# A change to a kernel

A Trainium2 kernel in raw Bass. Each change is traced through the code before it is run; then its result is given, and at the end why.

## The inputs

From the reference program:

~~~python
kernel_name = 'mk_decoder_preln_d1_seqx_r4_3ad1a2'
~~~

The reference program's inputs, by name, type and shape:

~~~text
x: float32 [4, 1024, 256]
ctx_1024: float32 [4, 77, 256]
mask_BxSxS2_ik1: int32 [4, 1024, 77]
L0_attn_Wq: float32 [256, 256]
L0_attn_bq: float32 [256]
L0_attn_Wk: float32 [256, 64]
L0_attn_bk: float32 [64]
L0_attn_Wv: float32 [256, 64]
L0_attn_bv: float32 [64]
L0_attn_Wo: float32 [256, 256]
L0_attn_bo: float32 [256]
L0_xattn_Wq: float32 [16, 256, 64]
L0_xattn_Wk: float32 [16, 256, 64]
L0_xattn_Wv: float32 [16, 256, 64]
L0_xattn_Wo: float32 [1024, 256]
L0_ffn_ln_scale: float32 [256]
L0_ffn_ln_bias: float32 [256]
L0_ffn_gate_w: float32 [8, 256]
L0_ffn_Wg: float32 [8, 256, 512]
L0_ffn_Wu: float32 [8, 256, 512]
L0_ffn_Wd: float32 [8, 512, 256]
L0_ffn_sWg: float32 [256, 512]
L0_ffn_sWu: float32 [256, 512]
L0_ffn_sWd: float32 [512, 256]
~~~

## The kernel

This version passes the check below. Parts that the changes do not touch are left out, as marked.

~~~python
import math
import concourse.bass as bass
from concourse import mybir
from contextlib import ExitStack
F32 = mybir.dt.float32
F32R = mybir.dt.float32r
BF16 = mybir.dt.bfloat16
I32 = mybir.dt.int32
U32 = mybir.dt.uint32
ALU = mybir.AluOpType
ACT = mybir.ActivationFunctionType
AX = mybir.AxisListType
P = 128
D = 256
# ... lines 15 to 18 left out
NT = B * TB
PRODUCTS = [(0, 0), (0, 1), (1, 0)]
# ... lines 21 to 28 left out
NE = 8
TOP = 2
NTM = (TOP * B * S + NE * (P - 1)) // P
# ... lines 32 to 37 left out
HALF = 512
# ... lines 39 to 45 left out
def at(i, per, plus):
    return i * per + plus
def peeled(i, below):
    return isinstance(i, int) and i < below
def staggered(eng, n, lags, step):
    depth = max(lags) + 1
    low = depth + 1 + (depth + 1) % 2
    for s in range(low):
        step(lambda lag, s=s: (s - lag, (s - lag) % 2) if 0 <= s - lag < n else None)
    if low < n:
        with eng.Fori(low // 2, n // 2) as j:
            for e in range(2):
                step(lambda lag, j=j, e=e: (j * 2 + (e - lag), (e - lag) % 2))
    for s in range(n, n + depth - 1):
        step(lambda lag, s=s: (s - lag, (s - lag) % 2) if 0 <= s - lag < n else None)
# ... lines 61 to 73 left out
    X, ident, VA, q_parts, k_parts = T["X"], T["ident"], T["VA"], T["q_parts"], T["k_parts"]
    with ExitStack() as ctx:
        def sb(name, shape, dt=F32):
            return ctx.enter_context(nc.sbuf_tensor(name, shape, dt))
        def sem(name):
            return ctx.enter_context(nc.semaphore(name))
# ... lines 80 to 92 left out
        psT = ctx.enter_context(nc.psum_tensor("psT", [P, 2, HALF], F32))
# ... lines 94 to 112 left out
        stored = [sem("stored_even"), sem("stored_odd")]
# ... lines 114 to 116 left out
        block = ctx.enter_context(nc.Block())
# ... lines 118 to 155 left out
            def step(quad):
                if t := quad(0):
                    i, e = t
                    pool.wait_ge(veps_done, at(i, 1, 1))
                    pool.tensor_tensor(rstd[:, e, :], var_eps[:, e, :], neg_half[:, :], ALU.pow).then_inc(rstd_done, 1)
                    pool.wait_ge(rstd_done, at(i, 1, 1))
                    if isinstance(i, int) and i in (1, 2):
                        top = (i - 1) * ROWS
                        pool.memset(T["KS"].bitcast(F32)[top + 2 * HD:top + ROWS, :, :], 1.0).then_inc(consts, 1)
                        pool.wait_ge(consts, 5 + i)
# ... lines 166 to 291 left out
        def sb(name, shape, dt=F32):
            return ctx.enter_context(nc.sbuf_tensor(name, shape, dt))
        def sem(name):
            return ctx.enter_context(nc.semaphore(name))
# ... lines 296 to 317 left out
        exp_done = sem("exp_done")
# ... lines 319 to 321 left out
        block = ctx.enter_context(nc.Block())
# ... lines 323 to 335 left out
            def load(i, slot):
                if not (isinstance(i, int) and i < SLOTS):
                    sp.wait_ge(pv_done, count(i, NC, -NC * (SLOTS - 1)))
                load_group(sp, T, i, slot)
# ... lines 340 to 488 left out
EARLY_TILES = 24
# ... lines 490 to 500 left out
    X, OU, ident = T["X"], T["OU"], T["ident"]
    with ExitStack() as ctx:
        def sb(name, shape, dt=F32):
            return ctx.enter_context(nc.sbuf_tensor(name, shape, dt))
        def sem(name):
            return ctx.enter_context(nc.semaphore(name))
# ... lines 507 to 513 left out
        psU = ctx.enter_context(nc.psum_tensor("psU", [P, 2, HALF], F32))
        psY = ctx.enter_context(nc.psum_tensor("psY", [P, 2, HALF], F32))
        w_in = sem("so_w_in")
# ... lines 517 to 523 left out
        y_done = sem("so_y_done")
        x_added = sem("so_x_added")
        block = ctx.enter_context(nc.Block())
        @block.sync
        def _(sp):
            sp.dma_start(wo[:, :, :], T["Wo"].rearrange("(k p) n -> p k n", p=P)).then_inc(w_in, 16)
            sp.dma_start(bo[:, :], T["bo"].rearrange("(a n) -> a n", a=1).to_broadcast([P, D])).then_inc(w_in, 16)
            def load(i, e):
                if not peeled(i, 2):
                    sp.wait_ge(rows_done, at(i, 1, -1))
                sp.dma_start(OT[:, e, :, :], OU[:, :, bass.ds(i * P, P)]).then_inc(sums_in[e], 16)
            load(0, 0)
            load(1, 1)
            with sp.Fori(1, NT // 2) as j:
                load(j * 2, 0)
                load(j * 2 + 1, 1)
            for e in range(2):
                sp.wait_ge(sums_in[e], 16 * (NT // 2))
        @block.gpsimd
        def _(pool):
            pool.wait_ge(w_in, 32)
            with pool.Fori(0, NT) as i:
                pool.tensor_tensor(X[:, i, :], X[:, i, :], bo[:, :], ALU.add).then_inc(bias_added, 1)
                pool.wait_ge(bias_added, at(i, 1, 1))
# ... lines 548 to 598 left out
        def _(act):
            def copy(i, e):
                act.wait_ge(turned, at(i, 1, 1))
                if not peeled(i, 2):
                    act.wait_ge(y_done, at(i, 1, -1))
                act.activation(ONT[:, e, :, :], psU[:, e, 0:D].rearrange("p (k n) -> p k n", k=KD), ACT.Copy).then_inc(turned_in, 1)
            copy(0, 0)
            copy(1, 1)
            with act.Fori(1, NT // 2) as j:
                copy(j * 2, 0)
                copy(j * 2 + 1, 1)
def phase_context(nc, T):
    ident, MX, VO, mx_kept, mx_in = T["ident"], T["MX"], T["VO"], T["mx_kept"], T["mx_in"]
    ORDER = [2, 3, 0, 1]
    with ExitStack() as ctx:
        def sb(name, shape, dt=F32):
            return ctx.enter_context(nc.sbuf_tensor(name, shape, dt))
        def sem(name):
            return ctx.enter_context(nc.semaphore(name))
# ... lines 618 to 625 left out
        psT = ctx.enter_context(nc.psum_tensor("psTc", [P, 1, HALF], F32))
# ... lines 627 to 639 left out
        block = ctx.enter_context(nc.Block())
# ... lines 641 to 673 left out
        def _(pool):
            pool.memset(VZ[:, :, :], 0.0).then_inc(cleared, 1)
# ... lines 676 to 786 left out
def phase_cross(nc, T):
    X, XF, LG, ident, MX, VO = T["X"], T["XF"], T["LG"], T["ident"], T["MX"], T["VO"]
    mx_kept, mx_in = T["mx_kept"], T["mx_in"]
    with ExitStack() as ctx:
        def sb(name, shape, dt=F32):
            return ctx.enter_context(nc.sbuf_tensor(name, shape, dt))
        def sem(name):
            return ctx.enter_context(nc.semaphore(name))
# ... lines 795 to 820 left out
        psY = ctx.enter_context(nc.psum_tensor("psYx", [P, 1, HALF], F32))
        L_LN, L_XT, L_S, L_SM, L_E, L_Y, L_XF, L_XR, L_RT, L_LM, L_LG = LAGS = range(11)
# ... lines 823 to 827 left out
        w_in = sem("n_w_in")
        shared_in, shared_high, shared_low, kept = sem("x_shared_in"), sem("x_shared_high"), sem("x_shared_low"), sem("x_kept")
# ... lines 830 to 846 left out
        exp_done = sem("x_exp_done")
# ... lines 848 to 851 left out
        y_done, y_in = sem("x_y_done"), sem("x_y_in")
        block = ctx.enter_context(nc.Block())
# ... lines 854 to 858 left out
        def _(sp):
# ... lines 860 to 864 left out
            def load(i):
                if i >= 2:
                    sp.wait_ge(s_in, 3 * (i - 2) + 3)
                sp.dma_start(mask[:, i % 2, :], mk[i, :, :]).then_inc(mask_in[i % 2], 16)
# ... lines 869 to 872 left out
            def keep(i):
                sp.wait_ge(xf_done, i + 1)
                sp.dma_start(T["xf_rows"][i * P:(i + 1) * P, :], XF[:, i, :]).then_inc(kept, 16)
                if i >= EARLY_TILES:
                    sp.dma_start(T["acc"][i * P:(i + 1) * P, :], X[:, i, :]).then_inc(kept, 16)
# ... lines 878 to 890 left out
        def _(pool):
            pool.memset(neg_half[:, :], -0.5).then_inc(const, 1)
# ... lines 893 to 902 stand in the diff
                    if not peeled(i, 2):
                        pool.wait_ge(exp_done, at(i, XH, -XH))
# ... lines 905 to 907 left out
                if t := tile(L_LN):
                    i, e = t
# ... lines 910 to 915 stand in the diff
                        pool.wait_ge(n_veps_done[n], at(i, 1, 1))
                        pool.tensor_tensor(n_rstd[:, n, e:e + 1], n_var_eps[:, n, e:e + 1], neg_half[:, :], ALU.pow).then_inc(n_rstd_done[n], 1)
                        pool.wait_ge(n_rstd_done[n], at(i, 1, 1))
            staggered(pool, NT, LAGS, step)
        @block.tensor
        def _(pe):
            def step(tile):
                def scores(banks):
                    if t := tile(L_S):
# ... lines 925 to 927 left out
                        for n in banks:
                            first, heads = SBANKS[n]
# ... lines 930 to 991 left out
        def _(dve):
# ... lines 993 to 1008 left out
            def add_eps(n, t):
                i, e = t
                _, _, source, source_done, out, done = norm(n, e)
                dve.wait_ge(source_done, at(i, 1, 1))
                dve.tensor_scalar(out, source[:, 1:2], LN_EPS, None, ALU.add).then_inc(done, 1)
            def step(tile):
# ... lines 1015 to 1085 left out
                if t := tile(L_LN):
# ... lines 1087 to 1090 left out
                    dve.tensor_scalar(xn[:, e, :], X[:, i, :], mean_var[:, e, 0:1], rstd[:, e:e + 1],
                                      ALU.subtract, ALU.mult).then_inc(xn_done, 1)
                if t := tile(L_XF):
                    aggregate(1, t)
                    add_eps(1, t)
# ... lines 1096 to 1104 stand in the diff
                        i, e = t
                        act.wait_ge(neg_done, at(i, 1, 1))
                        if heads[0] == 0 and not peeled(i, 2):
# ... lines 1108 to 1132 left out
                if t := tile(L_XT):
                    i, e = t
                    act.wait_ge(xt_done, at(i, 1, 1))
# ... lines 1136 to 1141 stand in the diff
KF = FI // P
TOPK_EPS = 1e-5
LATE = NT - EARLY_TILES
def tile_semaphores(stack, nc):
    return [stack.enter_context(nc.semaphore(f"tile_{name}")) for name in (
        "t_done", "t_high", "t_in", "g_done", "u_done", "silu_done", "h_done", "ht_done", "ht_high", "ht_in", "y_done", "y_in")]
def shared_places(nc, T):
    offset = (nc.sbuf_usable_end - 24 * 1024) // 32 * 32
    T["shared_from"] = offset
    T["shared_split"], T["shared_raw"] = [], []
    for name, shape in (("swg", [P, KD, FI]), ("swu", [P, KD, FI]), ("swd", [P, KF, D])):
        size = 4 * shape[1] * shape[2]
        high = nc.alloc_sbuf_tensor_at(f"{name}_high", shape, F32R, offset=offset)
        low = nc.alloc_sbuf_tensor_at(f"{name}_low", shape, F32R, offset=offset + size)
        T["shared_raw"].append(nc.alloc_sbuf_tensor_at(f"{name}_raw", shape, F32, offset=offset + size))
        T["shared_split"].append((high, low))
        offset += 2 * size
def expert_places(nc, T):
    T["split"] = []
    for weight, tokens in (("WG", "X"), ("WU", "XF")):
# ... lines 1162 to 1272 stand in the diff
            return ctx.enter_context(nc.semaphore(name))
        place = [T["place"]["WD"]]
        def sb(name, shape, dt=F32):
            t = nc.alloc_sbuf_tensor_at(name, shape, dt, offset=place[0])
            place[0] += -(-4 * math.prod(shape[1:]) // 32) * 32
            return t
        A3 = [P, NT, NE]
        top = sb("r_top", [P, NT])
        ex = sb("r_ex", A3)
# ... lines 1282 to 1290 left out
        before = sb("r_before", [P, P])
# ... lines 1292 to 1302 left out
        expert = sb("r_expert", [P, NTM])
# ... lines 1304 to 1310 left out
        max_off = sem("r_max_off")
        exp_done = sem("r_exp_done")
        chosen_done = sem("r_chosen_done")
        counted = sem("r_counted")
        slots_done = sem("r_slots_done")
        spare_set = sem("r_spare_set")
        scattered = sem("r_scattered")
        slots_in = sem("r_slots_in")
# ... lines 1319 to 1325 stand in the diff
            return ap.rearrange("p (a e) -> p a e", a=1).to_broadcast(A3)
        def route(dve):
# ... lines 1328 to 1394 left out
            link(dve.tensor_scalar(expert[:, :], tile_no[:, :], ends[:, c, 0:1], None, ALU.is_ge))
            for x in range(1, NE - 1):
# ... lines 1397 to 1453 stand in the diff
            pool.wait_ge(const, 1)
# ... lines 1455 to 1470 left out
            rows = slot_rows.rearrange("(p t) c -> p t c", p=P)
# ... lines 1472 to 1484 left out
        def _(pe):
            tensor(pe)
# ... lines 1487 to 1499 stand in the diff
        def sem(name):
            return ctx.enter_context(nc.semaphore(name))
# ... lines 1502 to 1508 stand in the diff
        psU = ctx.enter_context(nc.psum_tensor("m_psU", [P, 2, HALF], F32))
# ... lines 1510 to 1528 stand in the diff
                    pool.wait_ge(added, 16 * i)
                pool.indirect_dma_start(out=acc, out_offset=bass.IndirectOffsetOnAxis(ap=tokens[:, i:i + 1], axis=0),
                                        in_=yt[:, i % 2, :], in_offset=None, compute_op=ALU.add).then_inc(added, 16)
            gather(0)
            for i in range(NTM + 2):
                if i + 1 < NTM:
                    gather(i + 1)
# ... lines 1536 to 1549 stand in the diff
                    if not peeled(i, 1):
                        pe.wait_ge(ht_in, at(i, 1, base))
                    for k in range(KF):
                        mm = pe.transpose(psH[:, 0, k * P:(k + 1) * P], SG[:, e, k * P:(k + 1) * P], ident[:, :])
                    mm.then_inc(ht_done, 1)
# ... lines 1555 to 1571 stand in the diff
                        mm = pe.transpose(psT[:, 0, k * P:(k + 1) * P], xt[:, e, k * P:(k + 1) * P], ident[:, :])
                    mm.then_inc(t_done, 1)
                if t := tile(2):
                    i, e = t
                    pe.wait_ge(ht_in, at(i, 1, base + 1))
# ... lines 1577 to 1588 stand in the diff
                    dve.tensor_tensor(xT[1][:, e, :, :], psT[:, 0, 0:D].rearrange("p (k n) -> p k n", n=P), xT[0][:, e, :, :],
                                      ALU.subtract).then_inc(t_in, 1)
                if t := tile(1):
                    i, e = t
                    dve.wait_ge(silu_done, at(i, 1, base + 1))
                    dve.wait_ge(u_done, at(i, 1, base + 1))
                    dve.tensor_tensor(SG[:, e, :], psU[:, e, :], SG[:, e, :], ALU.mult).then_inc(h_done, 1)
# ... lines 1596 to 1605 stand in the diff
                if t := tile(2):
                    i, e = t
# ... lines 1608 to 1614 stand in the diff
                    if not peeled(i, 2):
                        act.wait_ge(ht_done, at(i, 1, base - 1))
                    act.activation(SG[:, e, :], psG[:, e, :], ACT.Silu).then_inc(silu_done, 1)
                if t := tile(0):
                    i, e = t
                    act.wait_ge(t_done, at(i, 1, base + 1))
# ... lines 1621 to 1674 stand in the diff
            return nc.dram_tensor(name, shape, dt, kind="Internal").ap()
        T["place"] = {}
        def sb(stack, name, shape, dt=F32):
            T["place"][name] = -(-nc.sbuf_base // 32) * 32
            T[name] = stack.enter_context(nc.sbuf_tensor(name, shape, dt))
# ... lines 1680 to 1686 left out
        T["mx_in"] = ctx.enter_context(nc.semaphore("mx_in"))
        T["waited_dve"] = ctx.enter_context(nc.semaphore("waited_dve"))
        T["waited_pool"] = ctx.enter_context(nc.semaphore("waited_pool"))
        sb(ctx, "X", [P, NT, D])
        sb(ctx, "ident", [P, P])
# ... lines 1692 to 1701 left out
        sb(ctx, "XF", [P, NT, D])
        sb(ctx, "LG", [P, NT, NE])
        with ExitStack() as cross:
            T["MX"] = [cross.enter_context(nc.sbuf_tensor(f"MX_{part}", [P, 2, KD, XH * SC], F32R)) for part in ("high", "low")]
            sb(cross, "VO", [P, B, NPK, D])
            phase_context(nc, T)
# ... lines 1708 to 1713 stand in the diff
            sb(experts, "tile_expert", [P, NTM], I32)
            sb(experts, "WG", [P, NE, KD, FI])
            sb(experts, "WU", [P, NE, KD, FI])
            sb(experts, "WD", [P, NE, KF, D])
# ... lines 1718 to 1724 stand in the diff
    from concourse.bass_utils import run_bass_kernel_spmd
    def rows(name):
# ... lines 1727 to 1750 left out
    T = {name: nc.dram_tensor(f"in_{name}", a.shape, mybir.dt.from_np(a.dtype), kind="ExternalInput").ap()
         for name, a in arrays.items()}
# ... lines 1753 to 1756 left out
~~~

## The check

Each version is built for the chip and then run in the instruction-level simulator with its race detector on. The run must end, and the outputs must be finite and agree with the reference within bounds. A version can fail by a data race, a semaphore race, a deadlock, NaN or inf, wrong values, a read of memory that it has not written, or a refusal by the build. The simulator fills memory that was never written with NaN and refuses most reads of bytes that still belong to an earlier tile.

## Change 1, to the kernel above

~~~diff
--- before.py
+++ after.py
@@ -893,10 +893,6 @@
             pool.wait_ge(const, 1)
             pool.memset(PX[:, :, XH * SC:NPK * P], 0.0).then_inc(const, 1)
             pool.wait_ge(const, 2)
-            for n, (high, low) in enumerate(T["shared_split"]):
-                pool.wait_ge(shared_high, n + 1)
-                pool.tensor_tensor(low[:, :, :], T["shared_raw"][n][:, :, :], high[:, :, :], ALU.subtract).then_inc(shared_low, 1)
-                pool.wait_ge(shared_low, n + 1)
             def step(tile):
                 if t := tile(L_S):
                     i, e = t
@@ -910,6 +906,12 @@
                     pool.wait_ge(veps_done, at(i, 1, 1))
                     pool.tensor_tensor(rstd[:, e:e + 1], var_eps[:, e:e + 1], neg_half[:, :], ALU.pow).then_inc(rstd_done, 1)
                     pool.wait_ge(rstd_done, at(i, 1, 1))
+                if (t := tile(L_E)) and isinstance(t[0], int) and t[0] < len(T["shared_split"]):
+                    n = t[0]
+                    high, low = T["shared_split"][n]
+                    pool.wait_ge(shared_high, n + 1)
+                    pool.tensor_tensor(low[:, :, :], T["shared_raw"][n][:, :, :], high[:, :, :], ALU.subtract).then_inc(shared_low, 1)
+                    pool.wait_ge(shared_low, n + 1)
                 for n, lag in enumerate((L_Y, L_XF)):
                     if t := tile(lag):
                         i, e = t
@@ -1096,9 +1098,6 @@
             staggered(dve, NT, LAGS, step)
         @block.scalar
         def _(act):
-            act.wait_ge(shared_in, 16 * 3)
-            for n, (high, low) in enumerate(T["shared_split"]):
-                act.activation(high[:, :, :], T["shared_raw"][n][:, :, :], ACT.Copy).then_inc(shared_high, 1)
             def step(tile):
                 def exps(heads):
                     if t := tile(L_SM):
@@ -1136,6 +1135,10 @@
                     if not peeled(i, 2):
                         act.wait_ge(s_done, at(i, 3, -3))
                     act.activation(xnT[0][:, e, :, :], psX[:, 0, 0:D].rearrange("p (k n) -> p k n", n=P), ACT.Copy).then_inc(xt_high, 1)
+                if (t := tile(L_S)) and isinstance(t[0], int) and t[0] < len(T["shared_split"]):
+                    n = t[0]
+                    act.wait_ge(shared_in, 16 * 3)
+                    act.activation(T["shared_split"][n][0][:, :, :], T["shared_raw"][n][:, :, :], ACT.Copy).then_inc(shared_high, 1)
                 exps(range(EARLY, XH))
             staggered(act, NT, LAGS, step)
 FI = 512
@@ -1162,111 +1165,119 @@
         high, low = (nc.alloc_sbuf_tensor_at(f"m_{place}_split", [P, NE, KD, FI], F32R, offset=T["place"][place])
                      for place in (tokens, weight))
         T["split"].append((T[weight], high, low))
-def shared_tiles(nc, ctx, T, tag, n, base, high_base, x_of, x_ready, beside, result):
+STRAIGHT = 14
+LOOPED = 6
+SPLIT_AT = {8: 6, 10: 7}
+LOAD_ORDER = [6, 7, 0, 1, 2, 3, 4, 5]
+def stepped(eng, n, straight, step, beside):
+    for s in range(straight):
+        step(lambda lag, s=s: (s - lag, (s - lag) % 2) if s >= lag else None)
+        beside(eng, s)
+    with eng.Fori(straight // 2, n // 2) as j:
+        for e in range(2):
+            step(lambda lag, j=j, e=e: (j * 2 + (e - lag), (e - lag) % 2))
+        beside(eng, j)
+    for s in (n, n + 1):
+        step(lambda lag, s=s: (s - lag, (s - lag) % 2) if s - lag < n else None)
+def shared_tiles(nc, ctx, T, xt, x_in, beside, result):
     ident = T["ident"]
     wg, wu, wd = T["shared_split"]
     def sb(name, shape, dt=F32):
-        return ctx.enter_context(nc.sbuf_tensor(f"{tag}_{name}", shape, dt))
+        return ctx.enter_context(nc.sbuf_tensor(f"e_{name}", shape, dt))
     def psum(name, banks):
-        return ctx.enter_context(nc.psum_tensor(f"{tag}_{name}", [P, banks, HALF], F32))
+        return ctx.enter_context(nc.psum_tensor(f"e_{name}", [P, banks, HALF], F32))
     xfT = [sb(f"xfT{part}", [P, 2, KD, P], F32R) for part in range(2)]
     SG = sb("silu", [P, 2, FI])
     HT = [sb(f"hT{part}", [P, 2, KF, P], F32R) for part in range(2)]
     psG, psU, psT, psH, psY = psum("psG", 2), psum("psU", 2), psum("psT", 1), psum("psH", 1), psum("psY", 1)
     t_done, t_high, t_in, g_done, u_done, silu_done, h_done, ht_done, ht_high, ht_in, y_done, y_in = T["tile_sems"]
-    steps = n + 2
     def tensor(pe):
-        for s in range(steps):
-            beside["tensor"](pe, s)
-            i = s - 2
-            if 0 <= i < n:
-                pe.wait_ge(h_done, base + i + 1)
-                if i:
-                    pe.wait_ge(ht_in, base + i)
+        def step(tile):
+            if t := tile(2):
+                i, e = t
+                pe.wait_ge(h_done, at(i, 1, 1))
+                if not peeled(i, 1):
+                    pe.wait_ge(ht_in, at(i, 1, 0))
                 for k in range(KF):
-                    mm = pe.transpose(psH[:, 0, k * P:(k + 1) * P], SG[:, i % 2, k * P:(k + 1) * P], ident[:, :])
+                    mm = pe.transpose(psH[:, 0, k * P:(k + 1) * P], SG[:, e, k * P:(k + 1) * P], ident[:, :])
                 mm.then_inc(ht_done, 1)
-            i = s - 1
-            if 0 <= i < n:
-                pe.wait_ge(t_in, base + i + 1)
+            if t := tile(1):
+                i, e = t
+                pe.wait_ge(t_in, at(i, 1, 1))
                 for w, bank, done, read in ((wg, psG, g_done, silu_done), (wu, psU, u_done, h_done)):
-                    if i >= 2:
-                        pe.wait_ge(read, base + i - 1)
+                    if not peeled(i, 2):
+                        pe.wait_ge(read, at(i, 1, -1))
                     for k in range(KD):
                         for a, b in PRODUCTS:
-                            mm = pe.matmul(bank[:, i % 2, :], xfT[a][:, i % 2, k, :], w[b][:, k, :], start=(k == 0 and (a, b) == PRODUCTS[0]),
+                            mm = pe.matmul(bank[:, e, :], xfT[a][:, e, k, :], w[b][:, k, :], start=(k == 0 and (a, b) == PRODUCTS[0]),
                                            stop=(k == KD - 1 and (a, b) == PRODUCTS[-1]))
                     mm.then_inc(done, 1)
-            i = s
-            if i < n:
-                x_ready(pe, i)
-                if i:
-                    pe.wait_ge(t_in, base + i)
+            if t := tile(0):
+                i, e = t
+                pe.wait_ge(x_in[e], at(i - e, 8, 16))
+                if not peeled(i, 1):
+                    pe.wait_ge(t_in, at(i, 1, 0))
                 for k in range(KD):
-                    mm = pe.transpose(psT[:, 0, k * P:(k + 1) * P], x_of(i)[:, k * P:(k + 1) * P], ident[:, :])
+                    mm = pe.transpose(psT[:, 0, k * P:(k + 1) * P], xt[:, e, k * P:(k + 1) * P], ident[:, :])
                 mm.then_inc(t_done, 1)
-            i = s - 2
-            if 0 <= i < n:
-                pe.wait_ge(ht_in, base + i + 1)
-                if i:
-                    pe.wait_ge(y_in, base + i)
+            if t := tile(2):
+                i, e = t
+                pe.wait_ge(ht_in, at(i, 1, 1))
+                if not peeled(i, 1):
+                    pe.wait_ge(y_in, at(i, 1, 0))
                 for k in range(KF):
                     for a, b in PRODUCTS:
-                        mm = pe.matmul(psY[:, 0, 0:D], HT[a][:, i % 2, k, :], wd[b][:, k, :], start=(k == 0 and (a, b) == PRODUCTS[0]),
+                        mm = pe.matmul(psY[:, 0, 0:D], HT[a][:, e, k, :], wd[b][:, k, :], start=(k == 0 and (a, b) == PRODUCTS[0]),
                                        stop=(k == KF - 1 and (a, b) == PRODUCTS[-1]))
                 mm.then_inc(y_done, 1)
+        stepped(pe, EARLY_TILES, STRAIGHT, step, beside["tensor"])
     def vector(dve):
-        for s in range(steps):
-            i = s - 2
-            if 0 <= i < n:
-                dve.wait_ge(ht_high, high_base + i + 1)
-                dve.tensor_tensor(HT[1][:, i % 2, :, :], psH[:, 0, :].rearrange("p (k n) -> p k n", n=P), HT[0][:, i % 2, :, :],
+        def step(tile):
+            if t := tile(2):
+                i, e = t
+                dve.wait_ge(ht_high, at(i, 1, 1))
+                dve.tensor_tensor(HT[1][:, e, :, :], psH[:, 0, :].rearrange("p (k n) -> p k n", n=P), HT[0][:, e, :, :],
                                   ALU.subtract).then_inc(ht_in, 1)
-            i = s
-            if i < n:
-                dve.wait_ge(t_high, base + i + 1)
-                dve.tensor_tensor(xfT[1][:, i % 2, :, :], psT[:, 0, 0:D].rearrange("p (k n) -> p k n", n=P), xfT[0][:, i % 2, :, :],
+            if t := tile(0):
+                i, e = t
+                dve.wait_ge(t_high, at(i, 1, 1))
+                dve.tensor_tensor(xfT[1][:, e, :, :], psT[:, 0, 0:D].rearrange("p (k n) -> p k n", n=P), xfT[0][:, e, :, :],
                                   ALU.subtract).then_inc(t_in, 1)
-            i = s - 1
-            if 0 <= i < n:
-                dve.wait_ge(silu_done, base + i + 1)
-                dve.wait_ge(u_done, base + i + 1)
-                dve.tensor_tensor(SG[:, i % 2, :], psU[:, i % 2, :], SG[:, i % 2, :], ALU.mult).then_inc(h_done, 1)
-            i = s - 2
-            if 0 <= i < n:
-                dve.wait_ge(y_done, base + i + 1)
+            if t := tile(1):
+                i, e = t
+                dve.wait_ge(silu_done, at(i, 1, 1))
+                dve.wait_ge(u_done, at(i, 1, 1))
+                dve.tensor_tensor(SG[:, e, :], psU[:, e, :], SG[:, e, :], ALU.mult).then_inc(h_done, 1)
+            if t := tile(2):
+                i, e = t
+                dve.wait_ge(y_done, at(i, 1, 1))
                 result(dve, i, psY[:, 0, 0:D]).then_inc(y_in, 1)
-            beside["vector"](dve, s)
-        beside["vector"](dve, steps)
+        stepped(dve, EARLY_TILES, STRAIGHT, step, beside["vector"])
     def scalar(act):
-        for s in range(steps):
-            i = s - 2
-            if 0 <= i < n:
-                act.wait_ge(ht_done, base + i + 1)
-                if i >= 2:
-                    act.wait_ge(y_done, base + i - 1)
-                act.activation(HT[0][:, i % 2, :, :], psH[:, 0, :].rearrange("p (k n) -> p k n", n=P), ACT.Copy).then_inc(ht_high, 1)
-            i = s - 1
-            if 0 <= i < n:
-                act.wait_ge(g_done, base + i + 1)
-                if i >= 2:
-                    act.wait_ge(ht_done, base + i - 1)
-                act.activation(SG[:, i % 2, :], psG[:, i % 2, :], ACT.Silu).then_inc(silu_done, 1)
-            i = s
-            if i < n:
-                act.wait_ge(t_done, base + i + 1)
-                if i >= 2:
-                    act.wait_ge(u_done, base + i - 1)
-                act.activation(xfT[0][:, i % 2, :, :], psT[:, 0, 0:D].rearrange("p (k n) -> p k n", n=P), ACT.Copy).then_inc(t_high, 1)
-            beside["scalar"](act, s)
-        beside["scalar"](act, steps)
+        def step(tile):
+            if t := tile(2):
+                i, e = t
+                act.wait_ge(ht_done, at(i, 1, 1))
+                if not peeled(i, 2):
+                    act.wait_ge(y_done, at(i, 1, -1))
+                act.activation(HT[0][:, e, :, :], psH[:, 0, :].rearrange("p (k n) -> p k n", n=P), ACT.Copy).then_inc(ht_high, 1)
+            if t := tile(1):
+                i, e = t
+                act.wait_ge(g_done, at(i, 1, 1))
+                if not peeled(i, 2):
+                    act.wait_ge(ht_done, at(i, 1, -1))
+                act.activation(SG[:, e, :], psG[:, e, :], ACT.Silu).then_inc(silu_done, 1)
+            if t := tile(0):
+                i, e = t
+                act.wait_ge(t_done, at(i, 1, 1))
+                if not peeled(i, 2):
+                    act.wait_ge(u_done, at(i, 1, -1))
+                act.activation(xfT[0][:, e, :, :], psT[:, 0, 0:D].rearrange("p (k n) -> p k n", n=P), ACT.Copy).then_inc(t_high, 1)
+        stepped(act, EARLY_TILES, STRAIGHT, step, beside["scalar"])
     return tensor, vector, scalar
-SPLIT_ORDER = [7, 6, 0, 1, 2, 3, 4, 5]
-def split_step(x):
-    return min(max(10 + 2 * SPLIT_ORDER.index(x), 4 * x + 7 if 4 * x < EARLY_TILES else 0), EARLY_TILES + 2)
 def phase_early(nc, T):
     X, XF, LG, tile_expert, slots, tokens = T["X"], T["XF"], T["LG"], T["tile_expert"], T["slots"], T["tokens"]
-    acc, slot_rows = T["acc"], T["slot_rows"]
+    slot_rows, acc_t = T["slot_rows"], T["acc"].rearrange("(t p) d -> t p d", p=P)
     t_done, y_in = T["tile_sems"][0], T["tile_sems"][-1]
     with ExitStack() as ctx:
         def sem(name):
@@ -1319,7 +1330,7 @@
         w_in = [sem(f"m_w_in_{q}") for q in range(NE // 2)]
         wd_in = sem("m_wd_in")
         w_high, w_low = sem("m_w_high"), sem("m_w_low")
-        kept = [sem(f"e_kept_{q}") for q in range(EARLY_TILES // 4)]
+        kept = sem("e_kept")
         def over_e(ap):
             return ap.rearrange("p (t a) -> p t a", a=1).to_broadcast(A3)
         def over_t(ap):
@@ -1397,57 +1408,90 @@
                 link(dve.scalar_tensor_tensor(expert[:, :], tile_no[:, :], ends[:, c, x:x + 1], expert[:, :], ALU.is_ge, ALU.add))
             dve.tensor_copy(tile_expert[:, :], expert[:, :]).then_inc(slots_done, 1)
         chain = route(nc.vector)
+        def split_high(act, x, n):
+            for w, high, low in T["split"]:
+                act.activation(high[:, bass.ds(x, 1), :, :], w[:, bass.ds(x, 1), :, :], ACT.Copy).then_inc(w_high, 1)
+        def split_low(dve, x, n):
+            for m, (w, high, low) in enumerate(T["split"]):
+                dve.wait_ge(w_high, at(n, 2, m + 1))
+                dve.tensor_tensor(low[:, bass.ds(x, 1), :, :], w[:, bass.ds(x, 1), :, :], high[:, bass.ds(x, 1), :, :],
+                                  ALU.subtract).then_inc(w_low, 1)
+        def place_free(act, x):
+            act.wait_ge(kept, at(x, 64, 64))
+            act.wait_ge(t_done, at(x, 4, 4))
         def vector_beside(dve, s):
-            next(chain, None)
-            for x in SPLIT_ORDER:
-                if split_step(x) == s:
-                    for n, (w, high, low) in enumerate(T["split"]):
-                        dve.wait_ge(w_high, 2 * SPLIT_ORDER.index(x) + n + 1)
-                        dve.tensor_tensor(low[:, x, :, :], w[:, x, :, :], high[:, x, :, :], ALU.subtract).then_inc(w_low, 1)
+            if isinstance(s, int):
+                next(chain, None)
+                if s in SPLIT_AT:
+                    split_low(dve, SPLIT_AT[s], SPLIT_AT[s] - LOOPED)
+            else:
+                split_low(dve, s - STRAIGHT // 2, s - STRAIGHT // 2 + NE - LOOPED)
         def scalar_beside(act, s):
-            if s == 0:
-                act.wait_ge(max_off, 1)
-                act.activation(ex[:, :, :], ex[:, :, :], ACT.Exp).then_inc(exp_done, 1)
-            for x in SPLIT_ORDER:
-                if split_step(x) == s:
-                    act.wait_ge(w_in[SPLIT_ORDER.index(x) // 2], 64)
-                    if 4 * x < EARLY_TILES:
-                        act.wait_ge(kept[x], 16 * 4)
-                        act.wait_ge(t_done, 4 * x + 4)
-                    for w, high, low in T["split"]:
-                        act.activation(high[:, x, :, :], w[:, x, :, :], ACT.Copy).then_inc(w_high, 1)
+            if isinstance(s, int):
+                if s == 0:
+                    act.wait_ge(max_off, 1)
+                    act.activation(ex[:, :, :], ex[:, :, :], ACT.Exp).then_inc(exp_done, 1)
+                if s in SPLIT_AT:
+                    if s == min(SPLIT_AT):
+                        for pair_in in w_in:
+                            act.wait_ge(pair_in, 64)
+                    split_high(act, SPLIT_AT[s], SPLIT_AT[s] - LOOPED)
+            else:
+                place_free(act, s - STRAIGHT // 2)
+                split_high(act, s - STRAIGHT // 2, s - STRAIGHT // 2 + NE - LOOPED)
         def tensor_beside(pe, s):
-            if s == 6:
+            if isinstance(s, int) and s == 4:
                 pe.wait_ge(const, 2)
                 pe.wait_ge(chosen_done, 1)
                 flat = both[:, :, :].rearrange("p t e -> p (t e)")
                 pe.matmul(ps[:, 0, :, :].rearrange("p t e -> p (t e)"), before[:, :], flat, start=True, stop=True)
                 pe.matmul(ps[:, 1, :, :].rearrange("p t e -> p (t e)"), ones[:, :], flat, start=True, stop=True).then_inc(counted, 1)
         def add_to_x(dve, i, y):
-            return dve.tensor_tensor(X[:, i, :], y, X[:, i, :], ALU.add)
+            return dve.tensor_tensor(X[:, bass.ds(i, 1), :], y.rearrange("p (a n) -> p a n", a=1), X[:, bass.ds(i, 1), :], ALU.add)
+        xt = ctx.enter_context(nc.sbuf_tensor("e_x", [P, 2, D], F32))
+        x_in = T["x_in"]
         tensor, vector, scalar = shared_tiles(
-            nc, ctx, T, "e", EARLY_TILES, 0, 0, lambda i: XF[:, i, :], lambda pe, i: None,
-            {"tensor": tensor_beside, "vector": vector_beside, "scalar": scalar_beside}, add_to_x)
+            nc, ctx, T, xt, x_in, {"tensor": tensor_beside, "vector": vector_beside, "scalar": scalar_beside}, add_to_x)
         assert nc.sbuf_base <= T["shared_from"]
         block = ctx.enter_context(nc.Block())
         @block.sync
         def _(sp):
-            for x in SPLIT_ORDER:
+            def load(i, e):
+                sp.dma_start(xt[:, e, :], XF[:, bass.ds(i, 1), :]).then_inc(x_in[e], 16)
+            def keep(i):
+                sp.wait_ge(y_in, at(i, 1, 1))
+                sp.dma_start(acc_t[bass.ds(i, 1), :, :], X[:, bass.ds(i, 1), :]).then_inc(kept, 16)
+            load(0, 0)
+            load(1, 1)
+            for n, x in enumerate(LOAD_ORDER):
                 for name in ("Wg", "Wu"):
-                    sp.dma_start(T[name.upper()][:, x, :, :], T[name][x, :, :].rearrange("(k p) n -> p k n", p=P)).then_inc(w_in[SPLIT_ORDER.index(x) // 2], 16)
-            for i in range(EARLY_TILES):
-                if i == EARLY_TILES - 2:
-                    sp.wait_ge(slots_in, 16)
-                    sp.wait_ge(slots_done, 2)
-                    for x in range(NE):
-                        sp.dma_start(T["WD"][:, x, :, :], T["Wd"][x, :, :].rearrange("(k p) n -> p k n", p=P)).then_inc(wd_in, 16)
-                sp.wait_ge(y_in, i + 1)
-                sp.dma_start(acc[i * P:(i + 1) * P, :], X[:, i, :]).then_inc(kept[i // 4], 16)
-            for pair_in in w_in:
-                sp.wait_ge(pair_in, 64)
+                    sp.dma_start(T[name.upper()][:, x, :, :], T[name][x, :, :].rearrange("(k p) n -> p k n", p=P)).then_inc(w_in[n // 2], 16)
+            def pair(j):
+                sp.wait_ge(t_done, at(j, 2, 2))
+                load(j * 2 + 2, 0)
+                if not peeled(j, 2):
+                    sp.wait_ge(kept, at(j, 32, -32))
+                load(j * 2 + 3, 1)
+                if not peeled(j, 1):
+                    keep(j * 2 - 2)
+                    keep(j * 2 - 1)
+            pair(0)
+            pair(1)
+            with sp.Fori(2, EARLY_TILES // 2 - 1) as j:
+                pair(j)
+            sp.wait_ge(slots_in, 16)
+            sp.wait_ge(slots_done, 2)
+            for x in range(NE):
+                sp.dma_start(T["WD"][:, x, :, :], T["Wd"][x, :, :].rearrange("(k p) n -> p k n", p=P)).then_inc(wd_in, 16)
+            sp.wait_ge(kept, 16 * (EARLY_TILES - 4))
+            for i in range(EARLY_TILES - 4, EARLY_TILES):
+                keep(i)
+                if i % 2:
+                    sp.wait_ge(kept, 16 * i + 16)
             sp.wait_ge(wd_in, 16 * NE)
-            for stored in kept:
-                sp.wait_ge(stored, 16 * 4)
+            sp.wait_ge(kept, 16 * EARLY_TILES)
+            for e in range(2):
+                sp.wait_ge(x_in[e], 8 * EARLY_TILES)
         @block.gpsimd
         def _(pool):
             pool.memset(ones[:, :], 1.0).then_inc(const, 1)
@@ -1487,13 +1531,18 @@
         @block.vector
         def _(dve):
             vector(dve)
+            split_low(dve, LOOPED - 1, NE - 1)
             dve.wait_ge(slots_done, 2)
         @block.scalar
         def _(act):
             scalar(act)
+            place_free(act, LOOPED - 1)
+            split_high(act, LOOPED - 1, NE - 1)
 def phase_experts(nc, T):
     ident, WD, tile_expert, slots, tokens = (T[k] for k in ("ident", "WD", "tile_expert", "slots", "tokens"))
     xf_rows, acc = T["xf_rows"], T["acc"]
+    out = T["out"].rearrange("b s d -> (b s) d")
+    first = EARLY_TILES * P
     with ExitStack() as ctx:
         def sb(name, shape, dt=F32):
             return ctx.enter_context(nc.sbuf_tensor(name, shape, dt))
@@ -1502,7 +1551,9 @@
         xt = sb("m_x", [P, 2, D])
         xT = [sb(f"m_xT{part}", [P, 2, KD, P], F32R) for part in range(2)]
         SG = sb("m_silu", [P, 2, FI])
+        ht_place = -(-nc.sbuf_base // 32) * 32
         HT = sb("m_hT", [P, 2, KF, P])
+        HL = [nc.alloc_sbuf_tensor_at("m_hT_high", [P, 2, KF, P], F32R, offset=ht_place), sb("m_hT_low", [P, 2, KF, P], F32R)]
         yt = sb("m_y", [P, 2, D])
         assert nc.sbuf_base <= T["shared_from"]
         psG = ctx.enter_context(nc.psum_tensor("m_psG", [P, 2, HALF], F32))
@@ -1510,19 +1561,61 @@
         psT = ctx.enter_context(nc.psum_tensor("m_psT", [P, 1, HALF], F32))
         psH = ctx.enter_context(nc.psum_tensor("m_psH", [P, 1, HALF], F32))
         psY = ctx.enter_context(nc.psum_tensor("m_psY", [P, 2, HALF], F32))
-        x_in = [sem("m_x_even"), sem("m_x_odd")]
-        t_done, t_high, t_in, g_done, u_done, silu_done, h_done, ht_done, _, ht_in, y_done, y_in = T["tile_sems"]
+        gathered, x_in = [sem("m_x_even"), sem("m_x_odd")], T["x_in"]
+        t_done, t_high, t_in, g_done, u_done, silu_done, h_done, ht_done, ht_high, ht_in, y_done, y_in = T["tile_sems"]
         base = EARLY_TILES
+        N = NTM + LATE
         added = sem("m_added")
+        acc_in = [sem("m_acc_even"), sem("m_acc_odd")]
+        stored = [sem("m_stored_even"), sem("m_stored_odd")]
+        copied = sem("m_copied")
         block = ctx.enter_context(nc.Block())
-        SPLIT = T["split"]
+        SPLIT, SHARED = T["split"], T["shared_split"]
+        def late(i):
+            return isinstance(i, int) and i >= NTM
+        def steps(eng, step):
+            for s in range(4):
+                step(lambda lag, s=s: (s - lag, (s - lag) % 2) if s >= lag else None)
+            with eng.Fori(2, NTM // 2) as j:
+                for e in range(2):
+                    step(lambda lag, j=j, e=e: (j * 2 + (e - lag), (e - lag) % 2))
+            for s in range(NTM, N + 2):
+                step(lambda lag, s=s: (s - lag, (s - lag) % 2) if s - lag < N else None)
+        @block.sync
+        def _(sp):
+            def load(i):
+                sp.wait_ge(t_done, base + i - 1)
+                sp.dma_start(xt[:, i % 2, :], xf_rows[first + (i - NTM) * P:first + (i - NTM + 1) * P, :]).then_inc(x_in[i % 2], 16)
+            def load_sum(i):
+                if i >= NTM + 2:
+                    sp.wait_ge(stored[i % 2], 16 * ((i - NTM) // 2))
+                sp.dma_start(yt[:, i % 2, :], acc[first + (i - NTM) * P:first + (i - NTM + 1) * P, :]).then_inc(acc_in[i % 2], 16)
+            def store(i):
+                sp.wait_ge(y_in, base + i + 1)
+                sp.dma_start(out[first + (i - NTM) * P:first + (i - NTM + 1) * P, :], yt[:, i % 2, :]).then_inc(stored[i % 2], 16)
+            for i in range(NTM, NTM + 3):
+                load(i)
+            sp.wait_ge(added, 16 * NTM)
+            load_sum(NTM)
+            load_sum(NTM + 1)
+            sp.dma_start(out[0:first, :].rearrange("(p r) d -> p (r d)", p=P),
+                         acc[0:first, :].rearrange("(p r) d -> p (r d)", p=P)).then_inc(copied, 16)
+            for i in range(NTM, N):
+                if i + 3 < N:
+                    load(i + 3)
+                store(i)
+                if i + 2 < N:
+                    load_sum(i + 2)
+            sp.wait_ge(copied, 16)
+            for e in range(2):
+                sp.wait_ge(stored[e], 16 * (LATE // 2))
         @block.gpsimd
         def _(pool):
             def gather(i):
                 if i >= 2:
                     pool.wait_ge(t_done, base + i - 1)
                 pool.indirect_dma_start(out=xt[:, i % 2, :], out_offset=None, in_=xf_rows,
-                                        in_offset=bass.IndirectOffsetOnAxis(ap=tokens[:, i:i + 1], axis=0)).then_inc(x_in[i % 2], 16)
+                                        in_offset=bass.IndirectOffsetOnAxis(ap=tokens[:, i:i + 1], axis=0)).then_inc(gathered[i % 2], 16)
             def add(i):
                 pool.wait_ge(y_in, base + i + 1)
                 if i:
@@ -1536,14 +1629,12 @@
                 if i >= 2:
                     add(i - 2)
             pool.wait_ge(added, 16 * NTM)
-            for e in range(2):
-                pool.wait_ge(x_in[e], 16 * (NTM // 2))
         @block.tensor
         def _(pe):
             def expert_of(i):
                 return pe.value_load(tile_expert[0:1, bass.ds(i, 1)], min_val=0, max_val=NE - 1)
             def step(tile):
-                expert = {lag: expert_of(tile(lag)[0]) for lag in (1, 2) if tile(lag)}
+                expert = {lag: expert_of(tile(lag)[0]) for lag in (1, 2) if tile(lag) and not late(tile(lag)[0])}
                 if t := tile(2):
                     i, e = t
                     pe.wait_ge(h_done, at(i, 1, base + 1))
@@ -1555,17 +1646,21 @@
                 if t := tile(1):
                     i, e = t
                     pe.wait_ge(t_in, at(i, 1, base + 1))
-                    for (_, *w), bank, done, read in ((SPLIT[0], psG, g_done, silu_done), (SPLIT[1], psU, u_done, h_done)):
+                    for n, (bank, done, read) in enumerate(((psG, g_done, silu_done), (psU, u_done, h_done))):
                         if not peeled(i, 2):
                             pe.wait_ge(read, at(i, 1, base - 1))
                         for k in range(KD):
                             for a, b in PRODUCTS:
-                                mm = pe.matmul(bank[:, e, :], xT[a][:, e, k, :], w[b][:, expert[1], k, :], start=(k == 0 and (a, b) == PRODUCTS[0]),
+                                w = SHARED[n][b][:, k, :] if late(i) else SPLIT[n][1 + b][:, expert[1], k, :]
+                                mm = pe.matmul(bank[:, e, :], xT[a][:, e, k, :], w, start=(k == 0 and (a, b) == PRODUCTS[0]),
                                                stop=(k == KD - 1 and (a, b) == PRODUCTS[-1]))
                         mm.then_inc(done, 1)
                 if t := tile(0):
                     i, e = t
-                    pe.wait_ge(x_in[e], at(i - e, 8, 16))
+                    if late(i):
+                        pe.wait_ge(x_in[e], 8 * (base + i - e - NTM) + 16)
+                    else:
+                        pe.wait_ge(gathered[e], at(i - e, 8, 16))
                     if not peeled(i, 1):
                         pe.wait_ge(t_in, at(i, 1, base))
                     for k in range(KD):
@@ -1577,12 +1672,22 @@
                     if not peeled(i, 2):
                         pe.wait_ge(y_in, at(i, 1, base - 1))
                     for k in range(KF):
-                        mm = pe.matmul(psY[:, e, 0:D], HT[:, e, k, :], WD[:, expert[2], k, :], start=(k == 0), stop=(k == KF - 1))
+                        if late(i):
+                            for a, b in PRODUCTS:
+                                mm = pe.matmul(psY[:, e, 0:D], HL[a][:, e, k, :], SHARED[2][b][:, k, :], start=(k == 0 and (a, b) == PRODUCTS[0]),
+                                               stop=(k == KF - 1 and (a, b) == PRODUCTS[-1]))
+                        else:
+                            mm = pe.matmul(psY[:, e, 0:D], HT[:, e, k, :], WD[:, expert[2], k, :], start=(k == 0), stop=(k == KF - 1))
                     mm.then_inc(y_done, 1)
-            staggered(pe, NTM, range(3), step)
+            steps(pe, step)
         @block.vector
         def _(dve):
             def step(tile):
+                if (t := tile(2)) and late(t[0]):
+                    i, e = t
+                    dve.wait_ge(ht_high, base + i - NTM + 1)
+                    dve.tensor_tensor(HL[1][:, e, :, :], psH[:, 0, :].rearrange("p (k n) -> p k n", n=P), HL[0][:, e, :, :],
+                                      ALU.subtract).then_inc(ht_in, 1)
                 if t := tile(0):
                     i, e = t
                     dve.wait_ge(t_high, at(i, 1, base + 1))
@@ -1596,10 +1701,14 @@
                 if t := tile(2):
                     i, e = t
                     dve.wait_ge(y_done, at(i, 1, base + 1))
-                    if not peeled(i, 2):
-                        dve.wait_ge(added, at(i, 16, -16))
-                    dve.tensor_scalar(yt[:, e, :], psY[:, e, 0:D], slots[:, bass.ds(i, 1), 0], None, ALU.mult).then_inc(y_in, 1)
-            staggered(dve, NTM, range(3), step)
+                    if late(i):
+                        dve.wait_ge(acc_in[e], 16 * ((i - NTM) // 2 + 1))
+                        dve.tensor_tensor(yt[:, e, :], psY[:, e, 0:D], yt[:, e, :], ALU.add).then_inc(y_in, 1)
+                    else:
+                        if not peeled(i, 2):
+                            dve.wait_ge(added, at(i, 16, -16))
+                        dve.tensor_scalar(yt[:, e, :], psY[:, e, 0:D], slots[:, bass.ds(i, 1), 0], None, ALU.mult).then_inc(y_in, 1)
+            steps(dve, step)
         @block.scalar
         def _(act):
             def step(tile):
@@ -1608,7 +1717,10 @@
                     act.wait_ge(ht_done, at(i, 1, base + 1))
                     if not peeled(i, 2):
                         act.wait_ge(y_done, at(i, 1, base - 1))
-                    act.activation(HT[:, e, :, :], psH[:, 0, :].rearrange("p (k n) -> p k n", n=P), ACT.Copy).then_inc(ht_in, 1)
+                    if late(i):
+                        act.activation(HL[0][:, e, :, :], psH[:, 0, :].rearrange("p (k n) -> p k n", n=P), ACT.Copy).then_inc(ht_high, 1)
+                    else:
+                        act.activation(HT[:, e, :, :], psH[:, 0, :].rearrange("p (k n) -> p k n", n=P), ACT.Copy).then_inc(ht_in, 1)
                 if t := tile(1):
                     i, e = t
                     act.wait_ge(g_done, at(i, 1, base + 1))
@@ -1621,54 +1733,7 @@
                     if not peeled(i, 2):
                         act.wait_ge(u_done, at(i, 1, base - 1))
                     act.activation(xT[0][:, e, :, :], psT[:, 0, 0:D].rearrange("p (k n) -> p k n", n=P), ACT.Copy).then_inc(t_high, 1)
-            staggered(act, NTM, range(3), step)
-def phase_late(nc, T):
-    out = T["out"].rearrange("b s d -> (b s) d")
-    acc, xf_rows, y_in = T["acc"], T["xf_rows"], T["tile_sems"][-1]
-    first = EARLY_TILES * P
-    with ExitStack() as ctx:
-        def sem(name):
-            return ctx.enter_context(nc.semaphore(name))
-        xl = ctx.enter_context(nc.sbuf_tensor("l_x", [P, LATE, D], F32))
-        al = ctx.enter_context(nc.sbuf_tensor("l_acc", [P, LATE, D], F32))
-        x_in = [sem("l_x_first"), sem("l_x_rest")]
-        acc_in = sem("l_acc_in")
-        stored = sem("l_stored")
-        def x_ready(pe, i):
-            if i in (0, 2):
-                pe.wait_ge(x_in[i // 2], 16)
-        def add_to_acc(dve, i, y):
-            if i == 0:
-                dve.wait_ge(acc_in, 16)
-            return dve.tensor_tensor(al[:, i, :], y, al[:, i, :], ALU.add)
-        def nothing(engine, s):
-            return None
-        base = EARLY_TILES + NTM
-        tensor, vector, scalar = shared_tiles(
-            nc, ctx, T, "l", LATE, base, EARLY_TILES, lambda i: xl[:, i, :], x_ready, {"tensor": nothing, "vector": nothing, "scalar": nothing}, add_to_acc)
-        assert nc.sbuf_base <= T["shared_from"]
-        block = ctx.enter_context(nc.Block())
-        @block.sync
-        def _(sp):
-            rows = xf_rows[first:NT * P, :].rearrange("(t p) d -> p t d", p=P)
-            sp.dma_start(xl[:, 0:2, :], rows[:, 0:2, :]).then_inc(x_in[0], 16)
-            sp.dma_start(xl[:, 2:LATE, :], rows[:, 2:LATE, :]).then_inc(x_in[1], 16)
-            sp.dma_start(al[:, :, :], acc[first:NT * P, :].rearrange("(t p) d -> p t d", p=P)).then_inc(acc_in, 16)
-            sp.dma_start(out[0:first, :].rearrange("(p r) d -> p (r d)", p=P),
-                         acc[0:first, :].rearrange("(p r) d -> p (r d)", p=P)).then_inc(stored, 16)
-            for i in range(LATE):
-                sp.wait_ge(y_in, base + i + 1)
-                sp.dma_start(out[first + i * P:first + (i + 1) * P, :], al[:, i, :]).then_inc(stored, 16)
-            sp.wait_ge(stored, 16 * (1 + LATE))
-        @block.tensor
-        def _(pe):
-            tensor(pe)
-        @block.vector
-        def _(dve):
-            vector(dve)
-        @block.scalar
-        def _(act):
-            scalar(act)
+            steps(act, step)
 def decoder_layer(nc, T):
     with ExitStack() as ctx:
         def dram(name, shape, dt):
@@ -1708,6 +1773,7 @@
             shared_places(nc, T)
             phase_cross(nc, T)
         T["tile_sems"] = tile_semaphores(ctx, nc)
+        T["x_in"] = [ctx.enter_context(nc.semaphore(f"tile_x_{e}")) for e in ("even", "odd")]
         with ExitStack() as experts:
             sb(experts, "slots", [P, NTM, 2])
             sb(experts, "tokens", [P, NTM], U32)
@@ -1718,7 +1784,6 @@
             expert_places(nc, T)
             phase_early(nc, T)
             phase_experts(nc, T)
-        phase_late(nc, T)
 def kernel(**inputs):
     import numpy as np
     import concourse.bacc as bacc
~~~

### Trace

1. Hunks in order.
- Cross, Pool and Activation: the three shared-weight splits move from the preamble to `L_E` and `L_S` of tiles 0 to 2 (`shared_high`, `shared_low`, `shared_in`).
- `shared_tiles`: unrolled code becomes `stepped` (14 straight steps, `Fori(7, 12)`, steps 24 and 25). It reads a new `xt` (`e_x`) through `x_in`.
- `phase_early`: one `kept` semaphore, new split order, `place_free`, looped SP queue, routing matmul at s == 4.
- `phase_experts`: 8 late tiles are appended, with `HL`, `gathered`, `acc_in`, `stored`, `copied` and an SP block.
- `phase_late` is removed and `T["x_in"]` is added.

2. Sizes. `WG` split is 8·2·512·4 = 32 KiB placed on `X`, and expert x covers four tiles by the old `4 * x` rule, so NT = 32 and LATE = 8. The printed `NTM` formula gives 64 + 7 = 71, which is odd. With odd n the old `staggered(pe, NTM, ...)` would skip step 70 and hang, yet that version passes. Lines 32 to 37 are left out; the passing code requires an even NTM, taken as 72. Then `Fori(2, 36)` runs steps 4 to 71 and the tail runs 72 to 81, with N = 80.

3. Cross splits. Does act step 2+n come before pool's `wait_ge(shared_high, n + 1)` at step 4+n? Lags are 2 and 4, both in the 12 peeled steps, so n = 0, 1, 2 each occur once. Tail steps have i >= 22. The act part at step 2 uses only tiles 0 to 2 at lags up to 2 and needs nothing from pool step 4. `shared_in` was formerly awaited before any act work, so its loads cannot depend on act. Low overwrites raw only after high has been produced. Closed.

4. Early input ring. `pair(j)` waits `t_done` 2j+2, loads tile 2j+2 into slot 0 and 2j+3 into slot 1. For j = 0, tiles 0 and 1 are already transposed. For j = 5, t_done 12 frees tiles 10 and 11. For j = 10, tiles 22 and 23 load. PE waits 8(i-e)+16: tile 22 needs 192, tile 23 needs 192. One load per semaphore is in flight. The totals match SP's `8 * EARLY_TILES`.

5. `kept` is now shared by many DMAs. The Trainium skill's DMA page warns that two in-flight DMAs on one semaphore can satisfy a wait early. Can `wait_ge(kept, 64x+64)` pass with a store unfinished? Pair j waits 32j-32, exactly the 2j-2 stores issued earlier, before issuing stores 2j-2 and 2j-1. Only two are ever in flight, and 64(x+1) is the sum at the end of a pair. After j = 10, 20 stores exist; SP waits 320, then 352 and 384. No ambiguous wait remains.

6. `place_free`. High of x overwrites X and XF tiles 4x to 4x+3. x = 0 at j = 7 waits kept 64 and t_done 4; the latter implies the XF loads landed, because PE awaited them. x = 4 at j = 11 waits 320, from pair 10, needing t_done 22, y_in 20 and kept 288. PE and DVE supply those by step 21, before DVE's blocking split of j = 11. x = 5 waits 384 after the steps. x = 6 and 7 at steps 8 and 10 use tiles 24 to 31, already stored by cross.

7. Split counts. n is 0 and 1 straight, 2 to 6 in the loop, 7 at the end. DVE waits 2n+1 and 2n+2: 1, 2 first; 13, 14 for j = 11; 15, 16 last. Activation increments twice per expert in that order. `w_in` gets 4 DMAs of 16 per pair, and all four semaphores are awaited at s = 8.

8. Routing. Does the generator finish in 14 `next` calls rather than 27, and is `chosen_done` raised by call 4? PE now issues the counts after step 4, formerly before step 6, so a `chosen_done` in call 5 would close a cycle through t_done 6. Likewise a `counted` wait in call 3 or earlier would hang, but the old placement already excluded anything before call 5. Lines 1328 to 1394 are left out; no printed line shows a fault. This remains a risk.

9. `WD` overlays the routing scratch. SP still waits `slots_in` 16 and `slots_done` 2 before loading it, and those do not need SP's later stores. Closed.

10. Operands. `add_to_x` gives [P,1,D] on all sides. The DMA `xt[:, e, :]` from `XF[:, bass.ds(i, 1), :]` is [P,D] against [P,1,D], and `keep` pairs [1,P,D] with [P,1,D]. Element counts and order agree, dim 0 on the SBUF side is the partition, and the size-1 dimensions move nothing. The Trainium skill does not say whether the builder compares ranks, so some build risk stays.

11. Space in the experts phase, bytes: X 32768, ident 512, XF 32768, LG 1024, slots 576, tokens 288, tile_expert 288, three weights 98304: 166528. Phase tensors: xt 2048, xT 4096, SG 4096, HT 4096, HL low 4096, yt 2048: 20480. The sum is 187008. With the skill's SBUF page figure of about 208 KiB usable, `shared_from` is about 212,800 - 24576, or about 188,200, leaving about 1,200, provided the left-out lines 1692 to 1701 keep nothing alive. Early needs 19200, which is less. Expert PSUM is 2+2+1+1+2 = 8 banks.

12. Late inputs. `load(72)` waits t_done 95, so tile 70 has left slot 0; 73 waits 96; 74 waits 97. PE waits 8·24+16 = 208 on each `x_in`, equal to the 192 carried over plus one load. `load(79)` is issued at i = 76 after t_done 102, when tile 77 is transposed.

13. Could SP's wait for `added` 1152 block PE? It needs add(71), which needs y_in 96, produced at step 73. Tiles 72, 73 and 74 are already loaded, so step 73 completes. Then `load_sum(72)` and `(73)` write `yt` after every add has read it. Store 72 needs y_in 97 at step 74; store 73 needs step 75, whose tile 75 loads at i = 72. Store 74 needs tile 76, loaded at i = 73. The lead holds to 79.

14. `yt` reuse: load_sum(74) waits stored[0] 16, load_sum(76) waits 32, load_sum(79) waits stored[1] 48. `acc_in` waits go 16, 32, 48, 64. Each semaphore has one DMA in flight. The final stored value is 64 each. The bulk copy reads acc rows after all adds.

15. `HL[0]` aliases `HT`. Tile 72 slot 0 is written after y_done 95, so tile 70's matmul has read it. DVE waits `ht_high` 25, following the early phase's 24, and its subtract raises `ht_in`. Could DVE's increment for tile 72 precede act's for tile 71? No: DVE waits for act's later copy, and ACT is strict FIFO. psH reuse waits `ht_in` 97, covering both readers. `SHARED` bytes sit above the asserted base, so they survive.

16. Removed waits: pool's final `x_in` waits are covered by PE's `gathered` waits up to 16·36 = 576. `late` is false for loop registers, and the tail uses integers, so `expert` is absent only where the shared weights are chosen.

17. Weighing. No printed access fails. The riskiest new access is the split over live X tiles with one `kept`, closed by `sp.wait_ge(kept, at(j, 32, -32))`. Residual risks are the unseen routing yields (a hang), DMA ranks and the margin of about 1,200 bytes (a refusal). The forecast is a pass.

Verdict before the run: it passes the check (chance of passing: 77 in 100).

### Result

The version passed the check.

## Why change 1 passed

A near version failed with a semaphore race:

~~~text
SemaphoreRace: Activation (I-18587) waits for semaphore $243 e_kept >= 320, which can be met by SP (I-15040) (incremented it to 304), SP (I-15052) (incremented it to 320) and also by SP (I-15052) (incremented it to 320), SP (I-15066) (incremented it to 336): on hardware the wait may pass after either.
~~~

From that version to this one:

~~~diff
--- before.py
+++ after.py
@@ -1484,4 +1484,5 @@
             for x in range(NE):
                 sp.dma_start(T["WD"][:, x, :, :], T["Wd"][x, :, :].rearrange("(k p) n -> p k n", p=P)).then_inc(wd_in, 16)
+            sp.wait_ge(kept, 16 * (EARLY_TILES - 4))
             for i in range(EARLY_TILES - 4, EARLY_TILES):
                 keep(i)
@@ -1561,5 +1562,5 @@
         psH = ctx.enter_context(nc.psum_tensor("m_psH", [P, 1, HALF], F32))
         psY = ctx.enter_context(nc.psum_tensor("m_psY", [P, 2, HALF], F32))
-        x_in = T["x_in"]
+        gathered, x_in = [sem("m_x_even"), sem("m_x_odd")], T["x_in"]
         t_done, t_high, t_in, g_done, u_done, silu_done, h_done, ht_done, ht_high, ht_in, y_done, y_in = T["tile_sems"]
         base = EARLY_TILES
@@ -1615,5 +1616,5 @@
                     pool.wait_ge(t_done, base + i - 1)
                 pool.indirect_dma_start(out=xt[:, i % 2, :], out_offset=None, in_=xf_rows,
-                                        in_offset=bass.IndirectOffsetOnAxis(ap=tokens[:, i:i + 1], axis=0)).then_inc(x_in[i % 2], 16)
+                                        in_offset=bass.IndirectOffsetOnAxis(ap=tokens[:, i:i + 1], axis=0)).then_inc(gathered[i % 2], 16)
             def add(i):
                 pool.wait_ge(y_in, base + i + 1)
@@ -1657,5 +1658,8 @@
                 if t := tile(0):
                     i, e = t
-                    pe.wait_ge(x_in[e], at(i - e, 8, 8 * base + 16))
+                    if late(i):
+                        pe.wait_ge(x_in[e], 8 * (base + i - e - NTM) + 16)
+                    else:
+                        pe.wait_ge(gathered[e], at(i - e, 8, 16))
                     if not peeled(i, 1):
                         pe.wait_ge(t_in, at(i, 1, base))
~~~

The place that could most easily break is `place_free`. Activation waits for `kept` at `at(x, 64, 64)` and then writes the split over X tiles that SP stores from, and all 24 stores now share one semaphore.

The message gives the deciding rule, and the Trainium skill's DMA page gives it too: a later DMA's increments can fill a wait meant for an earlier one. The increments of each further store must therefore be ordered after those that the wait counts, or after the wait itself. Inside the loop, `sp.wait_ge(kept, at(j, 32, -32))` does this for 64 to 256. Its last trip, j = 10, waits for 288 and then issues stores 18 and 19, which end at 304 and 320. No further pair follows.

The value 320 that expert 4 needs is closed only by `sp.wait_ge(kept, 16 * (EARLY_TILES - 4))` before `keep(20)`. The near version lacks that line. Its message shows the same three stores: I-15040 to 304, I-15052 to 320, I-15066 to 336. Store 20 could fill the count while store 18 or 19 was still reading X. The value 384 is the total and cannot be met early.

The near version also let Pool's gathers and SP's loads share `x_in`. Its message does not reach that, and the effect of that sharing alone is not run.

On a chip. No chip run of this version is shown, and a pass in the simulator leaves that open.

The trace in hindsight. The forecast was right, and step 5 decided it with "SP waits 320, then 352 and 384".

Step 17 is false where the reuse is "closed by `sp.wait_ge(kept, at(j, 32, -32))`": that wait ends at 288, and 320 needs the wait before the last four stores.

Step 8 is false once and also falls short. False is "a `chosen_done` in call 5 would close a cycle": call 5 follows DVE step 4, which PE step 4 satisfies, so call 6 is the first to close it. True but one call short is "a `counted` wait in call 3 or earlier": PE step 4 needs `ht_in` 3 from DVE step 4, so call 4 hangs too.

Steps 2 and 8 leaned on left-out lines, and 11 partly. The pass settles the routing yields, the DMA ranks and the space for this build.

To carry over. When several semaphores for DMA stores are merged into one and the stores move into a loop, check every foreign wait threshold against the next store issued, above all at the seam where the loop's own wait stops and the tail begins.
